# A change to a kernel

A Trainium2 kernel in raw Bass. Each change is traced through the code before it is run; then its result is given, and at the end why.

## The inputs

From the reference program:

~~~python
kernel_name = 'mk_decoder_postln_d2_seqx_r4_792e1f'
~~~

The reference program's inputs, by name, type and shape:

~~~text
x: float32 [8, 256, 256]
ctx_768: float32 [8, 256, 192]
L0_attn_W_qkv: float32 [256, 768]
L0_attn_b_qkv: float32 [768]
L0_attn_W_vconv: float32 [256, 3]
L0_xattn_Wv: float32 [128, 256]
L0_xattn_bv: float32 [128]
L0_xattn_Wt: float32 [128, 192]
L0_xattn_bt: float32 [128]
L0_ffn_w1_w: float32 [1024, 256]
L0_ffn_w1_s: float32 [1024]
L0_ffn_w2_w: float32 [1024, 256]
L0_ffn_w2_s: float32 [1024]
L0_ffn_h1_w: float32 [1024, 1024]
L0_ffn_h1_s: float32 [1024]
L0_ffn_h2_w: float32 [1024, 1024]
L0_ffn_h2_s: float32 [1024]
L0_ffn_w3_w: float32 [256, 1024]
L0_ffn_w3_s: float32 [256]
L1_attn_Wqkv: float32 [768, 256]
L1_attn_bqkv: float32 [768]
L1_attn_Wout: float32 [256, 256]
L1_attn_bout: float32 [256]
L1_attn_proj: float32 [16, 16, 64]
L1_xattn_Wq: float32 [256, 256]
L1_xattn_bq: float32 [256]
L1_xattn_Wk: float32 [192, 256]
L1_xattn_bk: float32 [256]
L1_xattn_Wv: float32 [192, 256]
L1_xattn_bv: float32 [256]
L1_xattn_Wo: float32 [256, 256]
L1_xattn_bo: float32 [256]
L1_ffn_gate_w: float32 [256, 8]
L1_ffn_w1: float32 [8, 256, 1024]
L1_ffn_b1: float32 [8, 1024]
L1_ffn_w2: float32 [8, 1024, 256]
L1_ffn_b2: float32 [8, 256]
~~~

## The kernel

This version passes the check below. Parts that the changes do not touch are left out, as marked.

~~~python
from contextlib import ExitStack
import numpy as np
import concourse.bass as bass
from concourse import mybir
F32 = mybir.dt.float32
F32R = mybir.dt.float32r
U32 = mybir.dt.uint32
ALU = mybir.AluOpType
ACT = mybir.ActivationFunctionType
AX = mybir.AxisListType
P = 128
B, S, D = 8, 256, 256
DC = 192
TT = S // P
NT = B * TT
KC = D // P
CK = DC // 2
HID = 1024
FC = HID // P
NH, DH, M = 16, 16, 64
NE = 8
SB = 512
NSB = B * S // SB
BPS = SB // S
EPS_LN = 1e-5
DELTA = 1e-6
CLAMP = 10000.0
MASKED = -2.0 ** 126
CW = 1024
TOPK = 2
BT = 256
XPB = B * S // BT
NBK = (TOPK * B * S - NE) // BT + NE
NONE = 1 << 20
PAIRS = NH // 2
QUADS = NH // 4
NPIECE = 2 * KC + 2 * FC + 2
BR = BT // P
PAIR = 2
NQ = FC // PAIR
AHEAD = 2
W1C, W2C = KC * HID + FC, FC * D + D
def f(ap):
    return ap.bitcast(F32)
class Line:
    def __init__(self, e, own):
        self.e, self.own, self.n, self.met = e, own, 0, {}
    def wait_ge(self, sem, value):
        if value > self.met.get(id(sem), 0):
            self.e.wait_ge(sem, value)
            self.met[id(sem)] = value
    def mark(self, made):
        made.then_inc(self.own, 1)
        self.n += 1
    def wait_own(self):
        self.wait_ge(self.own, self.n)
class Use:
    def __init__(self, bank, filled, full, drained, turn):
        self.ap, self.filled, self.full, self.drained, self.turn = bank, filled, full, drained, turn
        self.done = turn + 1
def in_rounds(items):
    order = []
    for n, (first, prio, name, args, at) in enumerate(items):
        for step, r in enumerate(range(at) if isinstance(at, int) else at):
            order.append((first + r, prio if isinstance(prio, int) else prio[step], first, n, name, step, args))
    return [x[4:] for x in sorted(order)]
def ab_steps():
    items = [(0, 0, "X", (0,), 1), (5, 0, "RC", (), 1), (0, 0, "WQ", (), 1)]
    items += [(max(0, b - 2), 0, "X", (b,), 1) for b in range(1, B)]
    items += [(4, 0, "P0", (), 1)]
    items += [(1 + b, 1, "A", (b,), 6) for b in range(B)]
    items += [(2, 0, "WB", (), 1)]
    items += [(6 + b, 0, "B", (b,), 7) for b in range(B)]
    return in_rounds(items)
def de_steps():
    items = [(0, 5, "CN", (b,), 1) for b in range(B - BPS, B)]
    for b in range(B):
        d = 4 + PAIRS * b
        e = d + 18
        items.append((d - 4, 5, "XT", (b,), 1))
        items.append((d - 2, 5, "DPRE", (b,), (0, 0, 2)))
        items += [(d - 1 + 2 * i, (3, 2, 4, 3), "QUAD", (b, i), (0, 1, 1, 3)) for i in range(QUADS)]
        items += [(d + 5 + 4 * c, 5, "DDR", (b, c), 1) for c in range(KC)]
        items.append((d + 10, 5, "DFIN", (b,), 4))
        items.append((e - 6, 5, "EPRE", (b,), (0, 1, 2, 7)))
        items += [(e + p, (0, 1, 2), "PAIR", (b, p), (0, 2, 4)) for p in range(PAIRS)]
        items += [(e + 8 + 4 * c, 5, "EDR", (b, c), 1) for c in range(KC)]
        items.append((e + 13, 5, "EFIN", (b,), (0, 1, 2, 4, 4, 5, 7, 8)))
    return in_rounds(items)
def f_steps():
    return in_rounds([(NQ * j + q, 0, "BLK", (j, q), 4 if q == NQ - 1 else 3) for j in range(NBK) for q in range(NQ)])
def g_steps():
    return in_rounds([(b, 0, "SUM", (b,), 3) for b in range(B)])
AB, DE, FS, GS = ab_steps(), de_steps(), f_steps(), g_steps()
def bank_order():
    every, low, held, upper, wide = range(8), range(6), range(6, 8), range(4, 8), range(8, 10)
    out = []
    takes = {("A", 0): "vqk", ("A", 1): "scu", ("A", 2): "p", ("A", 3): "o", ("A", 5): "x",
             ("B", 1): "v", ("B", 2): "n", ("B", 4): "rd", ("B", 6): "x"}
    for name, step, args in AB:
        out += [((name, k, *args), every) for k in takes.get((name, step), "")]
    for s in range(NSB):
        for n in range(4):
            out += [(("C", "g", s, 2 * n + oo, mat), every) for oo in range(2) for mat in range(2)]
        out += [(("C", "h", s, layer, o), every) for layer in range(2) for o in range(FC)]
        out += [(("C", "y", b), every) for b in range(s * BPS, (s + 1) * BPS)]
    for name, step, args in DE:
        if name == "XT":
            out.append((("C", "x", *args), upper))
        elif name == "DPRE":
            out.append((("D", "qkv"[step], *args), upper))
        elif name == "QUAD" and step == 0:
            out.append((("D", "f", *args), wide))
        elif name == "QUAD" and step < 3:
            out.append((("D", "s", *args, step - 1), wide))
        elif name == "QUAD":
            out.append((("D", "a", *args), upper))
        elif name in ("DDR", "EDR"):
            out.append(((name[0], "t", *args), upper))
        elif name == "EPRE" and step:
            out.append((("E", "kqv"[step - 1], *args), upper))
        elif name == "PAIR" and step == 0:
            out.append((("E", "s", *args), wide))
        elif name == "PAIR" and step == 1:
            out += [(("E", "p", *args, i), upper) for i in range(2)]
        elif name == "PAIR" and args[1] % 2:
            out.append((("E", "a", args[0], args[1] // 2), upper))
        elif name in ("DFIN", "EFIN"):
            key = {0: "c", 1: "o", 3: "x", 5: "l", 7: "r"}.get(step)
            out += [((name[0], key, *args), upper)] if key else []
    out += [(("F", "n"), low), (("F", "i"), low), (("F", "x", 0), low)]
    for name, step, (j, q) in FS:
# ... lines 133 to 139 left out
def build(nc, a, out):
    ctx, mid, early, late = ExitStack(), ExitStack(), ExitStack(), ExitStack()
    first_pieces, dw_scope, part, fpart, cpart = (ExitStack() for _ in range(5))
    with ctx:
        def sem(name):
            return ctx.enter_context(nc.semaphore(name))
        def sb(name, shape, dt=F32, scope=ctx, side="left"):
            return scope.enter_context(nc.sbuf_tensor(name, shape, dt, side=side))
        def hilo(name, shape, scope, side="left"):
            return [sb(f"{name}_{n}", shape, F32R, scope, side) for n in ("hi", "lo")]
        def ring(n, make):
            return [make(i) for i in range(n)]
        psum = ctx.enter_context(nc.psum_tensor("bank", [P, 8 * 512], F32))
# ... lines 153 to 155 left out
        for key, group in bank_order():
            stage = "D" if key[:2] == ("C", "x") else key[0]
            if stage in "DF" and stage not in turns_before:
                turns_before[stage] = list(turns)
# ... lines 160 to 170 left out
        iota8 = sb("iota8", [P, NE])
        shares = sb("shares", [P, NT, TOPK])
        before = sb("before", [P, P], F32R)
        ones_r = sb("ones_r", [P, P], F32R)
        seen = sb("seen", [P, NE], F32R)
        codes = sb("codes", [P, NT, TOPK], U32)
        block_no = sb("block_no", [P, NBK])
        row_no = sb("row_no", [P, 1])
        none_t = sb("none", [P, (NE * B * S + BT) // P], U32)
        ln = {k: [(sb(f"ln{k}_stats{i}", [P, TT, 6]), sb(f"ln{k}_mv{i}", [P, TT, 2]), sb(f"ln{k}_rstd{i}", [P, TT]))
                  for i in range(2)] for k in "ABCDE"}
        s_var, s_pow, s_scale, s_x, s_xhi = ({k: sem(f"ln{k}_{n}") for k in "ABCDE" if n != "xhi" or k != "E"}
                                             for n in ("var", "pow", "scale", "x", "xhi"))
        xt_hi = sb("xt_hi", [P, KC, B * S], F32R, mid)
        xt_lo = sb("xt_lo", [P, KC, B * S], F32R, mid)
        resid = ring(3, lambda i: sb(f"resid{i}", [P, TT, D], F32, mid))
        ctx_raw = ring(2, lambda i: sb(f"ctx_raw{i}", [CK, 2, S], F32, mid))
        ctx_t = ring(2, lambda i: hilo(f"ctx{i}", [CK, 2, S], mid))
        stage_room = sb("staging", [P, 2 * KC * 3 * D], F32, mid)
        staging = [stage_room[:, i * KC * 3 * D:(i + 1) * KC * 3 * D] for i in range(2)]
        x_rows = nc.dram_tensor("x_rows", (B * S, D), F32, kind="Internal").ap()
        y_rows = nc.dram_tensor("y_rows", (TOPK * B * S, D), F32, kind="Internal").ap()
        split_qk = ring(2, lambda i: nc.dram_tensor(f"split_qk{i}", (2, 2, 4, 4 * DH, KC * S), F32, kind="Internal").ap())
        slot_codes = nc.dram_tensor("slot_codes", (NE * B * S + BT, 1), U32, kind="Internal").ap()
        def xt(b):
            return [(xt_hi[:, k, b * S:(b + 1) * S], xt_lo[:, k, b * S:(b + 1) * S]) for k in range(KC)]
        def staged(i, source):
            n = int(np.prod(source.shape[1:]))
            return staging[i][0:source.shape[0], 0:n].rearrange("p (a b) -> p a b", a=source.shape[1])
        xraw = ring(2, lambda i: sb(f"xraw{i}", [P, KC, S], F32, early))
        wqkv = hilo("wqkv", [P, KC, 3 * D], early)
        mask_a = sb("mask_a", [P, P], F32, early)
        bqkv = sb("bqkv", [P, 6], F32, early)
        wconv = sb("wconv", [P, KC, 3], F32, early)
        wraw = ring(3, lambda i: sb(f"wraw{i}", [P, CW], F32, first_pieces, "right"))
        wpiece = [hilo("wpiece0", [P, CW], first_pieces, "right")]
        qa = ring(2, lambda i: sb(f"qa{i}", [P, KC, S], F32, early))
        ka = ring(2, lambda i: sb(f"ka{i}", [P, KC, S], F32, early))
        vpad = ring(2, lambda i: sb(f"vpad{i}", [P, KC, S + 2], F32, early))
        uT = ring(2, lambda i: sb(f"uT{i}", [P, KC, S], F32, early))
        cT = ring(2, lambda i: sb(f"cT{i}", [P, KC, S], F32, early))
        utok = ring(2, lambda i: sb(f"utok{i}", [P, TT, D], F32, early))
        ctok = ring(2, lambda i: sb(f"ctok{i}", [P, TT, D], F32, early))
        prob_a = ring(2, lambda i: sb(f"probA{i}", [P, 3 * P], F32, early))
        probt_a = ring(2, lambda i: sb(f"probTA{i}", [P, 3 * P], F32, early))
        small_a = ring(3, lambda i: sb(f"smallA{i}", [P, 16], F32, early))
        ndiag_a = ring(2, lambda i: sb(f"ndiagA{i}", [P, TT, P], F32, early))
        wv_b, wt_b = hilo("bwv", [P, KC, P], early), hilo("bwt", [CK, 2, P], early)
        b_bias = sb("b_bias", [P, 2], F32, early)
        vt = ring(4, lambda i: sb(f"vt{i}", [P, 2, S], F32, early))
        sq = ring(2, lambda i: sb(f"sq{i}", [P, 2, S], F32, early))
        rn = ring(4, lambda i: sb(f"rn{i}", [P, 4], F32, early))
        dgt = ring(2, lambda i: sb(f"dgt{i}", [P, TT, P], F32, early))
        rec = ring(2, lambda i: sb(f"recB{i}", [P, TT, S], F32, early))
        early.close()
        l_ident, l_ab, l_mask, l_wqkv = sem("l_ident"), sem("l_ab"), sem("l_mask"), ring(3, lambda i: sem(f"l_wqkv{i}"))
        l_xt, l_x, l_stage = ring(2, lambda i: sem(f"l_xt{i}")), ring(2, lambda i: sem(f"l_x{i}")), ring(2, lambda i: sem(f"l_stage{i}"))
        l_ctx, l_piece = ring(2, lambda i: sem(f"l_ctx{i}")), ring(3, lambda i: sem(f"l_piece{i}"))
        l_rt, w_empty = sem("l_rt"), sem("w_empty")
        s_xdve, s_xpool, s_wqkv, s_bw, s_before = sem("xdve"), sem("xpool"), sem("wqkv"), sem("bw"), sem("before")
        s_const, s_rtmem, s_none, s_vz = sem("const"), sem("rtmem"), sem("none"), sem("vz")
        s_u, s_conv, s_nm, s_phi = sem("a_u"), sem("a_conv"), sem("a_nm"), sem("a_phi")
        s_ctx, s_rn, s_dg = sem("ctx"), sem("b_rn"), sem("b_dg")
        s_piece = sem("piece")
        scale_a = float(D) ** -0.5
        def third(w, k):
            n = "qkv".index(k) * D
            return w[:, :, n:n + D]
        dw = hilo("dw", [P, KC, 3 * D], dw_scope)
        wpiece += [hilo(f"wpiece{n}", [P, CW], late, "right") for n in (1, 2)]
        hid = ring(2, lambda i: hilo(f"hid{i}", [P, FC, SB], late, "right"))
        hf = ring(2, lambda i: sb(f"hf{i}", [P, SB], F32, late, "right"))
        sg = ring(2, lambda i: sb(f"sg{i}", [P, SB], F32, late, "right"))
        scl = sb("ffn_scales", [P, 4, FC], F32, late, "right")
        s3b = sb("ffn_s3", [P, D], F32, late, "right")
        late.close()
        first_pieces.close()
        l_ffn, s_hid, s_dw = sem("l_ffn"), sem("hid"), sem("dw")
        sbp = lambda name, shape, dt=F32: sb(name, shape, dt, part, "right")
        xd = [sbp(f"xd_{n}", [P, KC, S], F32R) for n in ("hi", "lo")]
        xe = [sbp(f"xe_{n}", [P, KC, S], F32R) for n in ("hi", "lo")]
        v_d = sbp("v_d", [P, TT, NH, 32])
        v_e = ring(2, lambda i: sbp(f"v_e{i}", [P, TT, NH, 32]))
        acc = {k: sbp(f"acc_{k}", [P, 2, S]) for k in "DE"}
        rin2 = {k: sbp(f"rin_{k}", [P, NH]) for k in "DE"}
        ctok2 = {k: sbp(f"ctxtok_{k}", [P, TT, D]) for k in "DE"}
        cT2 = {k: [sbp(f"ctxT_{k}_{n}", [P, KC, S], F32R) for n in ("hi", "lo")] for k in "DE"}
        eq, ek = hilo("eq", [P, KC, D], part, "right"), hilo("ek", [CK, 2, D], part, "right")
        ev, eo = hilo("ev", [CK, 2, D], part, "right"), hilo("eo", [P, KC, D], part, "right")
        ebq, ebk = sbp("ebq", [P, KC]), sbp("ebk", [P, KC])
        ebv, ebo = sbp("ebv", [P, D]), sbp("ebo", [P, D])
        dwo = [sbp(f"dwo_{n}", [P, KC, D], F32R) for n in ("hi", "lo")]
        proj = sbp("proj", [P, PAIRS, P])
        dbias, dbv, dbo = sbp("dbias", [P, 2 * KC]), sbp("dbv", [P, D]), sbp("dbo", [P, D])
        mask_d = sbp("mask_d", [P, 3 * P])
        qk_d = sbp("qkD", [P, KC, 2, S])
        feat = ring(2, lambda i: sbp(f"feat{i}", [P, 2, 2, S]))
        aw = ring(4, lambda i: sbp(f"aw{i}", [P, 2, 3 * P]))
        qk_raw, qk_hi, qk_lo = sbp("qk_raw", [P, KC, S]), sbp("qk_hi", [P, KC, S], F32R), sbp("qk_lo", [P, KC, S], F32R)
        q_e, k_e = ([x[:, i, :].rearrange("p (j s) -> p j s", j=PAIRS) for i in range(2)] for x in (xt_hi, xt_lo))
        top_e = ring(2, lambda i: sbp(f"topE{i}", [P, 2 * TT]))
        low_e = sbp("lowE", [P, 2 * TT])
        shift_e = ring(3, lambda i: sbp(f"shiftE{i}", [P, 2 * TT, S]))
        prob_e = [stage_room[:, i * 4 * S:(i + 1) * 4 * S].rearrange("p (i k s) -> p i k s", i=2, k=TT) for i in range(3)]
        xtf = sbp("xtf", [P, KC, S])
        rt = ring(2, lambda i: sbp(f"route{i}", [P, TT, 13, NE]))
        ridx = ring(2, lambda i: sbp(f"ridx{i}", [P, TT, NE], U32))
        slot = ring(2, lambda i: sbp(f"slot{i}", [P, TT, TOPK], U32))
        both = ring(2, lambda i: sbp(f"both{i}", [P, TT, NE], F32R))
# ... lines 280 to 318 left out
        def product(pe, o, pairs, start=True, stop=True):
            n = len(pairs)
            for i, ((sh, sl), (mh, ml)) in enumerate(pairs):
                pe.e.matmul(o, sl, mh, start=start and i == 0, stop=False)
                pe.e.matmul(o, sh, ml, start=False, stop=False)
                made = pe.e.matmul(o, sh, mh, start=False, stop=stop and i == n - 1)
            return made
        def transposes(pe, parts):
            for dst, src in parts:
                n = src.shape[0]
                made = pe.e.transpose(dst, src, ident[0:n, 0:n])
            return made
        def quarters(ap, tile):
            return [(ap[:, c * S + t * P:c * S + (t + 1) * P], tile[:, t, c * P:(c + 1) * P]) for c in range(KC) for t in range(TT)]
        def ln_stats(dve, fam, b, r):
            stats, mv, rstd = ln[fam][b % 2]
            dve.wait_own()
            for t in range(TT):
                made = dve.e.bn_stats(stats[:, t, :], r[:, t, :])
            dve.mark(made)
            dve.wait_own()
            dve.wait_ge(s_x[fam], b - 1)
            for t in range(TT):
                made = dve.e.bn_aggr(mv[:, t, :], stats[:, t, :])
            dve.mark(made)
            dve.wait_own()
            dve.e.tensor_scalar(rstd[:, :], mv[:, :, 1], EPS_LN, None, ALU.add).then_inc(s_var[fam], 1)
        def ln_pow(pool, fam, b):
            _, _, rstd = ln[fam][b % 2]
            pool.wait_ge(s_const, 1)
            pool.wait_ge(s_var[fam], b + 1)
            pool.e.tensor_tensor(rstd[:, :], rstd[:, :], minus_half[:, 0:TT], ALU.pow).then_inc(s_pow[fam], 1)
        def ln_scale(dve, fam, b):
            _, mv, rstd = ln[fam][b % 2]
            dve.wait_ge(s_pow[fam], b + 1)
            dve.e.scalar_tensor_tensor(out=mv[:, :, 0], in0=mv[:, :, 0], scalar=-1.0, in1=rstd[:, :], op0=ALU.mult,
                                       op1=ALU.mult).then_inc(s_scale[fam], 1)
        def ln_apply(act, fam, k, r):
            _, mv, rstd = ln[fam][k % 2]
            b = k % B
            act.wait_ge(s_scale[fam], k + 1)
            for t in range(TT):
                made = act.e.activation(x_tok[:, b * TT + t, :], r[:, t, :], ACT.Identity, scale=rstd[:, t:t + 1],
                                        bias=mv[:, t, 0:1])
            made.then_inc(s_x[fam], 1)
        def ln_pe(pe, fam, b):
            u = use[fam, "x", b]
            pe.wait_ge(l_ident, 32)
            pe.wait_ge(s_x[fam], b + 1)
            pe.wait_ge(u.drained, u.turn)
            transposes(pe, quarters(u.ap, x_tok[:, b * TT:(b + 1) * TT, :])).then_inc(u.filled, 1)
        def ln_hi(act, fam, b, hi):
            u = use[fam, "x", b]
            act.wait_ge(u.filled, u.full)
            act.e.activation(hi, u.ap[:, :].rearrange("p (c t) -> p c t", c=KC), ACT.Identity).then_inc(s_xhi[fam], 1)
        def ln_lo(dve, fam, b, hi, lo):
            u = use[fam, "x", b]
            dve.wait_ge(s_xhi[fam], b + 1)
            dve.e.tensor_tensor(lo, u.ap[:, :].rearrange("p (c t) -> p c t", c=KC), f(hi), ALU.subtract).then_inc(u.drained, 1)
        def xt_part(x, b):
            return x[:, :, b * S:(b + 1) * S]
        def wait_x(line, b):
            line.wait_ge(*((s_xdve, b + 1) if b < 2 else (s_xpool, b - 1)))
        def wait_xt(line, stage, b):
            u = use[stage, "x", b]
            line.wait_ge(u.drained, u.done)
        def stored(line, n):
            for which in range(2):
                line.wait_ge(w_qk[which], 16 * 8 * ((n + 1 - which) // 2))
        def piece_done(m):
            s, n = divmod(m, NPIECE)
            if n < 4:
                return use["C", "g", s, 2 * n + 1, 1]
            return use["C", "h", s, (n - 4) // FC, (n - 4) % FC] if n < NPIECE - 2 else use["C", "y", s * BPS + BPS - 1]
        def one_hot(line, b):
            r = rt[b % 2]
            oh, idf = r[:, :, 3:5, :], r[:, :, 6, :]
            line.wait_ge(l_rt, 16 * 5)
            line.wait_ge(s_rf, b + 1)
            for t in range(TT):
                for j in range(TOPK):
                    made = line.e.tensor_scalar(oh[:, t, j, :], iota8[:, :], idf[:, t, j:j + 1], None, ALU.is_equal)
            line.mark(made)
            line.wait_own()
            line.e.tensor_tensor(both[b % 2][:, :, :], oh[:, :, 0, :], oh[:, :, 1, :], ALU.add).then_inc(s_rb, 1)
        def set_shares(line, b):
            r = rt[b % 2]
            line.wait_ge(s_rs, b + 1)
            for t in range(TT):
                made = line.e.tensor_scalar(shares[:, b * TT + t, :], r[:, t, 2, 0:TOPK], r[:, t, 5, 3:4], 1.0, ALU.mult, ALU.mult)
            made.then_inc(s_sh, 1)
        def add_seen(line, b):
            u = use["E", "r", b]
            line.wait_ge(u.filled, u.full)
            line.wait_ge(s_seen, b)
            line.wait_ge(s_rb, b + 1)
            line.mark(line.e.tensor_tensor(seen[:, :], f(seen[:, :]), f(both[b % 2][:, 0, :]), ALU.add))
            line.wait_own()
            line.e.tensor_tensor(seen[:, :], f(seen[:, :]), f(both[b % 2][:, 1, :]), ALU.add).then_inc(s_seen, 1)
        def w1_cols(j, q):
            return w1raw[j % 4][:, 0:KC * HID].rearrange("p (k n) -> p k n", k=KC)[:, :, q * PAIR * P:(q + 1) * PAIR * P]
        def w2_cols(j, q):
            return w2raw[j % 4][:, q * PAIR * D:(q + 1) * PAIR * D].rearrange("p (k n) -> p k n", k=PAIR)
        def pool_program(pool):
            def split(pair, raw, done):
                pool.mark(pool.e.tensor_scalar(pair[0], raw, 1.0, 0.0, ALU.mult, ALU.add))
                pool.wait_own()
                pool.e.tensor_tensor(pair[1], raw, f(pair[0]), ALU.subtract).then_inc(done, 1)
            def piece(m):
                pool.wait_ge(l_piece[m % 3], 16 * (m // 3 + 1))
                if m >= 3:
                    old = piece_done(m - 3)
                    pool.wait_ge(old.filled, old.full)
                split([w[:, :] for w in wpiece[m % 3]], wraw[m % 3][:, :], s_piece)
            def context(n):
                pool.wait_ge(l_ctx[n % 2], 16 * (n // 2 + 1))
                if n >= 2:
                    old = use["B", "v", n - 2] if n < B + 2 else use["E", "v", n - 2 - B]
                    pool.wait_ge(old.filled, old.full)
                split([c[:, :, :] for c in ctx_t[n % 2]], ctx_raw[n % 2][:, :, :], s_ctx)
# ... lines 439 to 442 left out
            for name, step, args in AB:
# ... lines 444 to 471 left out
                elif name == "B":
# ... lines 473 to 475 left out
                    elif step == 2:
                        u = use["B", "n", b]
                        pool.wait_ge(u.drained, u.done)
                        pool.e.tensor_tensor(rn[b % 4][:, :], rn[b % 4][:, :], minus_half[:, :], ALU.pow).then_inc(s_rn, 1)
                    elif step == 4:
                        ln_pow(pool, "B", b)
# ... lines 482 to 491 left out
            def add_bias(stage, b, bo, l_bo, n_bo):
                before_it = "C" if stage == "D" else "D"
                old = use[before_it, "x", b]
                pool.wait_ge(l_bo, n_bo)
                pool.wait_ge(s_x[before_it], b + 1)
                pool.wait_ge(old.filled, old.full)
                for t in range(TT):
                    x = x_tok[:, b * TT + t, :]
                    made = pool.e.tensor_tensor(x, x, bo[:, :], ALU.add)
                made.then_inc(s_xb[stage], 1)
# ... lines 502 to 552 left out
            def gather(dst, rows, index, done):
                pool.e.indirect_dma_start(dst, None, rows, bass.IndirectOffsetOnAxis(ap=index, axis=0)).then_inc(done, 16)
            def gather_weights(j):
                pool.wait_ge(s_fw, 1)
                if j >= 4:
                    old = use["F", "h", j - 4, NQ - 1]
                    pool.wait_ge(old.drained, old.done)
                gather(w1raw[j % 4][:, :], a["F_w1"], wrow_i[:, j:j + 1], l_w1[j % 4])
                if j >= 4:
                    old = use["F", "y", j - 4]
                    pool.wait_ge(old.drained, old.done)
                gather(w2raw[j % 4][:, :], a["F_w2"], wrow_i[:, j:j + 1], l_w2[j % 4])
            def gather_x(j):
                pool.wait_ge(s_tok, 1)
                for i in range(2):
                    pool.wait_ge(w_rows[i], 16 * B // 2)
                if j >= 4:
                    old = use["F", "x", j - 4]
                    pool.wait_ge(old.filled, old.full)
                for t in range(BR):
                    gather(xg[j % 4][:, t, :], x_rows, token_i[:, t * NBK + j:t * NBK + j + 1], l_xg[j % 4])
            def split_w(n):
                pool.wait_ge(s_w2hi, n + 1)
                pool.e.tensor_tensor(w2[n % 6][1][:, 1, :], w2_cols(*divmod(n, NQ))[:, 1, :], f(w2[n % 6][0][:, 1, :]),
                                     ALU.subtract).then_inc(s_w2lp, 1)
# ... lines 578 to 607 left out
        def sync_program(sp):
            def load(dst, src, done):
                sp.e.dma_start(dst, src).then_inc(done, 16)
            def piece(m):
                if m >= 3:
                    sp.wait_ge(s_piece, m - 2)
                load(wraw[m % 3][:, :], a["C_w"][m % NPIECE], l_piece[m % 3])
            for name, step, args in AB:
                if name == "X":
                    b, = args
                    if b >= 2:
                        sp.wait_ge(*((s_xdve, b - 1) if b < 4 else (s_xpool, b - 3)))
                    load(xraw[b % 2][:, :, :], a["xT"][:, :, b * S:(b + 1) * S], l_xt[b % 2])
                    if b == 0:
# ... lines 622 to 680 left out
            def stack_heads(b, which):
                n, held = 2 * b + which, split_qk[b % 2][which]
                sp.wait_ge(l_qk[b % 2], 16 * 2 * (b // 2))
                for part, (src, done) in enumerate(((qk_hi, s_qkhi), (qk_lo, s_qklo))):
                    sp.wait_ge(done, n + 1)
                    for r in range(4):
                        if (r // 2 if which else r % 2) == part:
                            for i in range(2):
                                load(held[i, r], f(src[i * 4 * DH:(i + 1) * 4 * DH, :, :]).rearrange("p c s -> p (c s)"), w_qk[which])
                sp.wait_ge(w_qk[which], 16 * 8 * (b + 1))
                if b >= 2:
                    old = use["E", "s", b - 2, PAIRS - 1]
                    sp.wait_ge(old.filled, old.full)
                load(f((q_e if which else k_e)[b % 2]).rearrange("p j s -> p (j s)"),
                     held.rearrange("i r (d j) s -> (i r d) (j s)", j=4), l_qk[b % 2])
            for name, step, args in DE:
# ... lines 697 to 702 left out
                elif name == "EFIN" and step == 4:
                    sp.wait_ge(s_x["E"], b + 1)
                    load(x_rows[b * S:(b + 1) * S, :].rearrange("(t p) d -> p t d", p=P), x_tok[:, b * TT:(b + 1) * TT, :], w_rows[b % 2])
            for i in range(3):
# ... lines 707 to 710 left out
            for name, step, (b,) in GS:
                if step == 2:
                    sp.wait_ge(s_x["C"], B + b + 1)
                    load(out[b * TT:(b + 1) * TT].rearrange("t p d -> p t d"), x_tok[:, b * TT:(b + 1) * TT, :], w_out)
            sp.wait_ge(w_out, 16 * B)
# ... lines 716 to 719 left out
        def tensor_program(pe):
# ... lines 721 to 859 left out
            def drain_heads(stage, b, c):
                u, last = use[stage, "t", b, c], use[stage, "a", b, 2 * c + 1]
                pe.wait_ge(last.drained, last.done)
                pe.wait_ge(u.drained, u.turn)
                into = u.ap[:, :].rearrange("p (t q h) -> p t q h", t=TT, q=2)
                transposes(pe, [(into[:, t, q], acc[stage][:, q, t * P:(t + 1) * P]) for t in range(TT) for q in range(2)]).then_inc(u.filled, 1)
# ... lines 866 to 886 left out
            for name, step, args in DE:
                if name == "XT":
                    ln_pe(pe, "C", *args)
                elif name == "DPRE":
# ... lines 891 to 895 left out
                    if step < 2:
                        for c in range(KC):
                            col = (step * KC + c) * P
                            made = product(pe, u.ap[:, c * S:(c + 1) * S],
                                           [((dw[0][:, i, col:col + P], dw[1][:, i, col:col + P]), (xd[0][:, i, :], xd[1][:, i, :]))
                                            for i in range(KC)])
                    else:
                        for t in range(TT):
                            rows = slice(t * P, (t + 1) * P)
# ... lines 905 to 951 left out
                elif name == "EPRE" and step:
# ... lines 953 to 957 left out
                    if key == "q":
                        wait_xt(pe, "D", b)
                    else:
                        pe.wait_ge(s_ctx, B + b + 1)
                    pe.wait_ge(u.drained, u.turn)
                    for j in range(2):
# ... lines 964 to 968 left out
                        elif key == "k":
                            made = product(pe, u.ap[:, j * S:(j + 1) * S],
                                           [((ek[0][:, i, cols], ek[1][:, i, cols]), (cxh[:, i, :], cxl[:, i, :]))
                                            for i in range(2)])
                        else:
                            made = product(pe, u.ap[:, j * D:(j + 1) * D],
                                           [((cxh[:, i, cols], cxl[:, i, cols]), (ev[0][:, i, :], ev[1][:, i, :]))
# ... lines 976 to 1051 left out
            def block_x(j):
                u = use["F", "x", j]
                pe.wait_ge(l_xg[j % 4], 16 * BR * (j // 4 + 1))
                pe.wait_ge(u.drained, u.turn)
                transposes(pe, [(u.ap[:, c * BT + t * P:c * BT + (t + 1) * P], xg[j % 4][:, t, c * P:(c + 1) * P])
                                for c in range(KC) for t in range(BR)]).then_inc(u.filled, 1)
# ... lines 1058 to 1090 left out
        def scalar_program(act):
            act.wait_ge(s_const, 1)
            act.e.activation(small_a[0][:, 8:12], minus_half[:, :], ACT.Exp)
            for name, step, args in AB:
                if name == "A":
                    b, = args
                    ub = {k: use["A", k, b] for k in "qkvscupo"}
                    if step == 0:
                        act.wait_ge(l_ab, 32)
                        for k in "vqk":
# ... lines 1101 to 1104 left out
                            elif k == "v":
                                act.wait_ge(s_conv, b - 1)
                            else:
                                old = use["A", "s", b - 2]
                                act.wait_ge(old.filled, old.full)
                            for c in range(KC):
                                dst = vpad[b % 2][:, c, 1:S + 1] if k == "v" else (qa if k == "q" else ka)[b % 2][:, c, :]
                                made = act.e.activation(dst, u.ap[:, c * S:(c + 1) * S], ACT.Identity,
                                                        bias=bqkv[:, which * KC + c:which * KC + c + 1])
# ... lines 1114 to 1125 left out
                        if b >= 2:
                            old = use["A", "o", b - 2]
                            act.wait_ge(old.filled, old.full)
                        act.e.activation(ctok[b % 2][:, :, :], ub["c"].ap[:, :].rearrange("p (t d) -> p t d", t=TT),
                                         ACT.Identity).then_inc(ub["c"].drained, 1)
                        act.wait_ge(ub["u"].filled, ub["u"].full)
                        act.e.activation(utok[b % 2][:, :, :], ub["u"].ap[:, :].rearrange("p (t d) -> p t d", t=TT),
                                         ACT.Identity).then_inc(ub["u"].drained, 1)
                    elif step == 2:
                        u = ub["p"]
                        act.wait_ge(u.filled, u.full)
                        if b >= 2:
                            old = use["A", "o", b - 2]
                            act.wait_ge(old.filled, old.full)
                        act.e.activation(probt_a[b % 2][:, :], u.ap[:, 0:3 * P], ACT.Identity).then_inc(s_phi, 1)
                    elif step == 4:
                        ln_apply(act, "A", b, resid[b % 2])
                    elif step == 5:
                        ln_hi(act, "A", b, xt_part(xt_hi, b))
                elif name == "B":
                    b, = args
                    u = use["B", "v", b]
                    if step == 1:
                        halves = [(u.ap[:, i * S:(i + 1) * S], b_bias[:, i:i + 1]) for i in range(2)]
                        act.wait_ge(l_ident, 32)
                        act.wait_ge(u.filled, u.full)
                        if b >= 2:
                            old = use["B", "n", b - 2]
                            act.wait_ge(old.filled, old.full)
                        for i, (ps, bias) in enumerate(halves):
                            act.e.activation(sq[b % 2][:, i, :], ps, ACT.Square, bias=bias)
                        if b >= 4:
                            old = use["B", "d", b - 4]
                            act.wait_ge(old.filled, old.full)
                        for i, (ps, bias) in enumerate(halves):
                            made = act.e.activation(vt[b % 4][:, i, :], ps, ACT.Identity, bias=bias)
                        made.then_inc(u.drained, 1)
                    elif step == 3:
                        act.wait_ge(l_ident, 32)
                        act.wait_ge(s_rn, b + 1)
                        if b >= 2:
                            old = use["B", "r", b - 2]
                            act.wait_ge(old.filled, old.full)
                        for t in range(TT):
                            made = act.e.activation(dgt[b % 2][:, t, :], ident[:, :], ACT.Identity, scale=rn[b % 4][:, TT + t:TT + t + 1])
                        made.then_inc(s_dg, 1)
                    elif step == 4:
                        u = use["B", "r", b]
                        act.wait_ge(u.filled, u.full)
                        act.wait_ge(s_var["B"], b - 1)
                        for t in range(TT):
                            made = act.e.activation(rec[b % 2][:, t, :], u.ap[:, 0:S], ACT.Identity, scale=rn[b % 4][:, t:t + 1])
                        made.then_inc(u.drained, 1)
                    elif step == 5:
                        ln_apply(act, "B", b, resid[2])
                    elif step == 6:
                        ln_hi(act, "B", b, xt_part(xt_hi, b))
            for s in range(NSB):
                act.wait_ge(l_ffn, 32)
                for n in range(4):
                    for b in range((s - 1) * BPS, s * BPS) if s and n == 0 else ():
                        ln_apply(act, "C", b, resid[b % 3])
                    for oo in range(2):
                        o = 2 * n + oo
                        u = use["C", "g", s, o, 0]
                        act.wait_ge(u.filled, u.full)
                        if o >= 2 or s:
                            old = use["C", "g", *divmod(s * FC + o - 2, FC), 1]
                            act.wait_ge(old.drained, old.done)
                        act.e.activation(sg[o % 2][:, :], u.ap[:, :], ACT.Silu, scale=scl[:, 0, o:o + 1]).then_inc(u.drained, 1)
                for layer in range(2):
                    for o in range(FC):
                        u = use["C", "h", s, layer, o]
                        act.wait_ge(u.filled, u.full)
                        act.wait_ge(s_hid, (s * 3 + 1 + layer) * FC + o - 1)
                        act.e.activation(hf[o % 2][:, :], u.ap[:, :], ACT.Gelu, scale=scl[:, 2 + layer, o:o + 1]).then_inc(u.drained, 1)
            def keep_sums(stage, b, i):
                u = use[stage, "a", b, i]
                act.wait_ge(u.filled, u.full)
                if b or i >= 2:
                    old = use[stage, "t", *divmod(b * KC + i // 2 - 1, KC)]
                    act.wait_ge(old.filled, old.full)
                act.e.activation(acc[stage][:, i % 2, :], u.ap[:, 0:S], ACT.Identity).then_inc(u.drained, 1)
            def finish(stage, step, b):
                if step == 0:
                    u = use[stage, "c", b]
                    act.wait_ge(u.filled, u.full)
                    if b:
                        old = use[stage, "o", b - 1]
                        act.wait_ge(old.filled, old.full)
                    act.e.activation(cT2[stage][0][:, :, :], u.ap[:, :].rearrange("p (c s) -> p c s", c=KC),
                                     ACT.Identity).then_inc(s_cthi[stage], 1)
                elif step == 2:
                    ln_apply(act, stage, b, resid[b % 2 if stage == "D" else 2])
            for name, step, args in DE:
                if name == "CN":
                    b, = args
                    ln_apply(act, "C", b, resid[b % 3])
                elif name == "XT":
                    b, = args
                    if b:
                        old = use["D", "v", b - 1]
                        act.wait_ge(old.filled, old.full)
                    ln_hi(act, "C", b, xd[0][:, :, :])
                elif name == "DPRE" and step < 2:
                    b, = args
                    u = use["D", "qk"[step], b]
                    act.wait_ge(l_db, 80)
                    act.wait_ge(u.filled, u.full)
# ... lines 1235 to 1304 left out
            def split_w(n):
                j, q = divmod(n, NQ)
                act.wait_ge(l_w1[j % 4], 16 * (j // 4 + 1))
                if n >= 4:
                    old = use["F", "h", *divmod(n - 4, NQ)]
                    act.wait_ge(old.filled, old.full)
                act.e.activation(w1[n % 4][0][:, :, :], w1_cols(j, q), ACT.Identity).then_inc(s_w1hi, 1)
                act.wait_ge(l_w2[j % 4], 16 * (j // 4 + 1))
                act.wait_ge(s_y, n - 5)
                act.e.activation(w2[n % 6][0][:, :, :], w2_cols(j, q), ACT.Identity).then_inc(s_w2hi, 1)
            def block_x(j):
                u = use["F", "x", j]
                act.wait_ge(u.filled, u.full)
                if j >= 2:
                    old = use["F", "h", j - 2, NQ - 1]
                    act.wait_ge(old.filled, old.full)
                act.e.activation(xgt[j % 2][0][:, :, :], u.ap[:, :].rearrange("p (c t) -> p c t", c=KC), ACT.Identity).then_inc(s_xghi, 1)
# ... lines 1322 to 1339 left out
            for name, step, (b,) in GS:
                if step == 2:
                    ln_apply(act, "C", B + b, x_tok[:, b * TT:(b + 1) * TT, :])
        def vector_program(dve):
            def x_split(b):
                raw = xraw[b % 2]
                hi, lo = (x[:, :, b * S:(b + 1) * S] for x in (xt_hi, xt_lo))
                dve.wait_ge(l_xt[b % 2], 16 * (b // 2 + 1))
                dve.mark(dve.e.tensor_copy(hi, raw[:, :, :]))
                dve.wait_own()
                dve.e.tensor_tensor(lo, raw[:, :, :], f(hi), ALU.subtract).then_inc(s_xdve, 1)
            def w_split(pair, raw, done):
                dve.mark(dve.e.tensor_copy(pair[0], raw))
                dve.wait_own()
                dve.e.tensor_tensor(pair[1], raw, f(pair[0]), ALU.subtract).then_inc(done, 1)
            for name, step, args in AB:
# ... lines 1356 to 1364 left out
                elif name == "A":
                    b, = args
                    ub = {k: use["A", k, b] for k in "qkvscupo"}
                    small = small_a[b % 3]
                    mx, nmx, den, rin = (small[:, 2 * j:2 * j + 2] for j in range(4))
                    if step == 0:
                        vp, u_t, c_t = vpad[b % 2], uT[b % 2], cT[b % 2]
                        for c in range(KC):
                            dve.wait_ge(s_u, KC * b + c + 1)
                            if b >= 2:
                                old = use["A", "c", b - 2]
                                dve.wait_ge(old.filled, old.full)
                            dve.mark(dve.e.scalar_tensor_tensor(out=c_t[:, c, :], in0=vp[:, c, 0:S], scalar=wconv[:, c, 0:1],
                                                                in1=u_t[:, c, :], op0=ALU.mult, op1=ALU.add))
                            dve.wait_own()
                            made = dve.e.scalar_tensor_tensor(out=c_t[:, c, :], in0=vp[:, c, 1:S + 1], scalar=wconv[:, c, 1:2],
                                                              in1=c_t[:, c, :], op0=ALU.mult, op1=ALU.add)
                        made.then_inc(s_conv, 1)
                    elif step == 1:
                        u = ub["s"]
                        dve.wait_ge(u.filled, u.full)
                        dve.e.tensor_reduce(mx[:, 0:1], u.ap[:, 0:P], AX.X, ALU.max)
                        dve.mark(dve.e.tensor_reduce(mx[:, 1:2], u.ap[:, P:3 * P], AX.X, ALU.max))
                        dve.wait_own()
                        dve.e.tensor_scalar(nmx, mx, -scale_a, None, ALU.mult).then_inc(s_nm, 1)
                    elif step == 2:
                        u = ub["p"]
                        dve.wait_ge(l_ident, 32)
                        dve.wait_ge(s_phi, b + 1)
                        if b >= 2:
                            old = use["A", "o", b - 2]
                            dve.wait_ge(old.filled, old.full)
                        dve.e.scalar_tensor_tensor(out=ndiag_a[b % 2][:, :, :], in0=u.ap[:, :].rearrange("p (t k) -> p t k", t=TT)[:, :, 0:P],
                                                   scalar=-1.0, in1=ident[:, None, :].to_broadcast([P, TT, P]), op0=ALU.mult,
                                                   op1=ALU.mult).then_inc(u.drained, 1)
                        dve.wait_ge(ub["s"].drained, ub["s"].done)
                        dve.mark(dve.e.reciprocal(rin, den))
                    elif step == 3:
                        u, r = ub["o"], resid[b % 2]
                        dve.wait_own()
                        dve.wait_ge(u.filled, u.full)
                        dve.wait_ge(l_x[b % 2], 16 * (b // 2 + 1))
                        dve.wait_ge(s_x["A"], b - 1)
                        for t in range(TT):
                            made = dve.e.scalar_tensor_tensor(out=r[:, t, :], in0=u.ap[:, t * D:(t + 1) * D], scalar=rin[:, t:t + 1],
                                                              in1=x_tok[:, b * TT + t, :], op0=ALU.mult, op1=ALU.add)
                        made.then_inc(u.drained, 1)
                        dve.wait_ge(u.drained, u.done)
                        ln_stats(dve, "A", b, r)
                    elif step == 4:
                        ln_scale(dve, "A", b)
                    elif step == 5:
                        ln_lo(dve, "A", b, xt_part(xt_hi, b), xt_part(xt_lo, b))
                elif name == "B":
                    b, = args
                    rnb, recb, r = rn[b % 4], rec[b % 2], resid[2]
                    if step == 2:
                        u = use["B", "n", b]
                        dve.wait_ge(u.filled, u.full)
                        dve.e.tensor_copy(rnb[:, :], u.ap[:, 0:4]).then_inc(u.drained, 1)
                    elif step == 4:
                        ur, ud = use["B", "r", b], use["B", "d", b]
                        dve.wait_ge(ur.drained, ur.done)
                        dve.wait_ge(ud.filled, ud.full)
                        dve.e.scalar_tensor_tensor(out=recb[:, :, :], in0=recb[:, :, :], scalar=1e8,
                                                   in1=ud.ap[:, :].rearrange("p (t s) -> p t s", t=TT), op0=ALU.min,
                                                   op1=ALU.mult).then_inc(ud.drained, 1)
                        dve.wait_ge(ud.drained, ud.done)
                        dve.wait_ge(s_x["A"], b + 1)
                        dve.wait_ge(s_x["B"], b)
                        dve.mark(dve.e.tensor_tensor(r[:, :, :], recb[:, :, :], x_tok[:, b * TT:(b + 1) * TT, :], ALU.add))
                        ln_stats(dve, "B", b, r)
                    elif step == 5:
                        ln_scale(dve, "B", b)
                    elif step == 6:
                        ln_lo(dve, "B", b, xt_part(xt_hi, b), xt_part(xt_lo, b))
            def into_hidden(s, part, o, done):
                hi, lo = hid[part % 2]
                if part == 1:
                    old = use["C", "h", s - 1, 1, FC - 1] if s else None
                elif part == 2:
                    old = use["C", "h", s, 0, FC - 1]
                else:
                    old = use["C", "y", s * BPS - 1] if s else None
                if old:
                    dve.wait_ge(old.filled, old.full)
                dve.wait_ge(done.drained, done.done)
                dve.mark(dve.e.tensor_copy(hi[:, o, :], hf[o % 2][:, :]))
                dve.wait_own()
                dve.e.tensor_tensor(lo[:, o, :], hf[o % 2][:, :], f(hi[:, o, :]), ALU.subtract).then_inc(s_hid, 1)
            wait_xt(dve, "B", B - 1)
            for s in range(NSB):
                seqs = range(s * BPS, (s + 1) * BPS)
                dve.wait_ge(l_ffn, 32)
                for n in range(4):
                    for b in range((s - 1) * BPS, s * BPS) if s and n == 0 else ():
                        ln_scale(dve, "C", b)
                    for oo in range(2):
                        o = 2 * n + oo
                        gate, up = use["C", "g", s, o, 0], use["C", "g", s, o, 1]
                        dve.wait_ge(up.filled, up.full)
                        dve.wait_ge(gate.drained, gate.done)
                        dve.e.scalar_tensor_tensor(out=hf[o % 2][:, :], in0=up.ap[:, :], scalar=scl[:, 1, o:o + 1], in1=sg[o % 2][:, :],
                                                   op0=ALU.mult, op1=ALU.mult).then_inc(up.drained, 1)
                        into_hidden(s, 0, o, up)
                for layer in range(2):
                    for o in range(FC):
                        into_hidden(s, 1 + layer, o, use["C", "h", s, layer, o])
                if s == 0:
                    dve.wait_ge(l_stage[0], 32)
                    w_split([w[:, :, :] for w in dw], staged(0, a["D_w"]), s_dw)
                for b in seqs:
                    u, r = use["C", "y", b], resid[b % 3]
                    dve.wait_ge(u.filled, u.full)
                    dve.wait_ge(s_x["C"], b - 2)
                    for t in range(TT):
                        made = dve.e.tensor_tensor(r[:, t, :], u.ap[:, t * D:(t + 1) * D], s3b[:, :], ALU.mult)
                    made.then_inc(u.drained, 1)
                    dve.wait_ge(u.drained, u.done)
                    dve.wait_ge(s_x["B"], b + 1)
                    dve.mark(dve.e.tensor_tensor(r[:, :, :], r[:, :, :], x_tok[:, b * TT:(b + 1) * TT, :], ALU.add))
                    ln_stats(dve, "C", b, r)
            def values(stage, b, v, bias, last):
                u = use[stage, "v", b]
                if last:
                    dve.wait_ge(last.filled, last.full)
                dve.wait_ge(s_vone, 4)
                dve.wait_ge(u.filled, u.full)
                for t in range(TT):
                    made = dve.e.tensor_tensor(v[:, t, :, 0:DH], u.ap[:, t * D:(t + 1) * D].rearrange("p (h d) -> p h d", d=DH),
                                               bias[:, :].rearrange("p (h d) -> p h d", d=DH), ALU.add)
                made.then_inc(u.drained, 1)
# ... lines 1497 to 1517 left out
            def finish(stage, step, b):
# ... lines 1519 to 1524 left out
                elif step == 1:
                    u, r = use[stage, "o", b], resid[b % 2 if stage == "D" else 2]
                    dve.wait_ge(u.filled, u.full)
                    dve.wait_ge(s_xb[stage], b + 1)
                    dve.wait_ge(s_x["C"], B)
                    dve.wait_ge(s_x[stage], b - 1 if stage == "D" else b)
                    dve.e.tensor_tensor(r[:, :, :], u.ap[:, :].rearrange("p (t d) -> p t d", t=TT), x_tok[:, b * TT:(b + 1) * TT, :],
                                        ALU.add).then_inc(u.drained, 1)
# ... lines 1533 to 1536 left out
            for name, step, args in DE:
# ... lines 1538 to 1541 left out
                elif name == "DPRE" and step == 2:
                    b, = args
                    dve.wait_ge(l_db, 80)
                    values("D", b, v_d, dbv, use["D", "a", b - 1, QUADS - 1] if b else None)
                elif name == "QUAD" and step in (1, 2):
                    b, i = args
# ... lines 1548 to 1561 left out
                elif name == "EPRE" and step == 3:
                    b, = args
                    dve.wait_ge(l_eb, 64)
                    values("E", b, v_e[b % 2], ebv, use["E", "a", b - 2, QUADS - 1] if b >= 2 else None)
                elif name == "PAIR" and step == 0:
                    b, p = args
# ... lines 1568 to 1684 left out
            def split_w(n):
                j, q = divmod(n, NQ)
                dve.wait_ge(s_w1hi, n + 1)
                dve.e.tensor_tensor(w1[n % 4][1][:, :, :], w1_cols(j, q), f(w1[n % 4][0][:, :, :]), ALU.subtract).then_inc(s_w1lo, 1)
                dve.wait_ge(s_w2hi, n + 1)
                dve.e.tensor_tensor(w2[n % 6][1][:, 0, :], w2_cols(j, q)[:, 0, :], f(w2[n % 6][0][:, 0, :]),
                                    ALU.subtract).then_inc(s_w2lo, 1)
            def block_x(j):
                u = use["F", "x", j]
                dve.wait_ge(s_xghi, j + 1)
                dve.e.tensor_tensor(xgt[j % 2][1][:, :, :], u.ap[:, :].rearrange("p (c t) -> p c t", c=KC), f(xgt[j % 2][0][:, :, :]),
                                    ALU.subtract).then_inc(u.drained, 1)
# ... lines 1697 to 1719 left out
            for name, step, (b,) in GS:
                if step == 0:
                    dve.wait_ge(l_yc[b], 32)
                    dve.wait_ge(s_x["E"], b + 1)
                    dve.wait_ge(s_sh, B)
                    for k in range(TOPK):
# ... lines 1726 to 1736 left out
        def _(e):
            tensor_program(Line(e, own["pe"]))
        @block.scalar
        def _(e):
            scalar_program(Line(e, own["act"]))
        @block.vector
        def _(e):
            vector_program(Line(e, own["dve"]))
        @block.gpsimd
        def _(e):
            pool_program(Line(e, own["pool"]))
        @block.sync
        def _(e):
            sync_program(Line(e, None))
def kernel(**inputs):
    import concourse.bacc as _bacc
    from concourse.bass_utils import run_bass_kernel_spmd as _run
    g = {k: np.asarray(v) for k, v in inputs.items()}
    def rows(w, n=P):
        return w.reshape(w.shape[0] // n, n, *w.shape[1:]).swapaxes(0, 1)
    def cols(v):
        return v.reshape(-1, P).T
    def wide(v):
        return np.broadcast_to(v, (P, v.shape[0]))
# ... lines 1761 to 1812 left out
    nc = _bacc.Bacc("TRN2", target_bir_lowering=False, num_devices=1)
    arrays = {f"in_{k}": np.ascontiguousarray(v) for k, v in laid.items()}
    aps = {k: nc.dram_tensor(f"in_{k}", arrays[f"in_{k}"].shape, mybir.dt.from_np(arrays[f"in_{k}"].dtype),
                             kind="ExternalInput").ap() for k in laid}
    out = nc.dram_tensor("out_x", (NT, P, D), F32, kind="ExternalOutput").ap()
# ... lines 1818 to 1821 left out
~~~

## The check

Each version is built for the chip and then run in the instruction-level simulator with its race detector on. The run must end, and the outputs must be finite and agree with the reference within bounds. A version can fail by a data race, a semaphore race, a deadlock, NaN or inf, wrong values, a read of memory that it has not written, or a refusal by the build. The simulator fills memory that was never written with NaN and refuses most reads of bytes that still belong to an earlier tile. The race detector takes semaphore waits and drains, with what follows from them, as order. Queue order serves between TensorE's matmuls and transposes, except in the row-tile case below; on another engine it does not order a compute instruction's write after an earlier compute instruction's read, whatever the distance. It also counts as data races, when nothing orders them, two engines on one PSUM bank and 32-partition quadrant, reads included; two matmuls from different row tiles of one tiling mode into one bank and quadrant; and two Pool instructions in which different Q7 cores both read or both write the same 16 partitions, the cores being counted from each operand's start partition. A wait on an engine's compute instruction covers its earlier compute instructions. Most reads of SBUF or PSUM bytes last written under another tensor's name are refused, padding included.

## Change 1, to the kernel above

~~~diff
--- before.py
+++ after.py
@@ -70,7 +70,8 @@
     items += [(4, 0, "P0", (), 1)]
     items += [(1 + b, 1, "A", (b,), 6) for b in range(B)]
     items += [(2, 0, "WB", (), 1)]
-    items += [(6 + b, 0, "B", (b,), 7) for b in range(B)]
+    items += [(6 + b, 0, "B", (b,), 7) if b < B - 3 else
+              (6 + b, (0, 0, 0, 3, 0, 0, 4), "B", (b,), (0, 1, 2, 2, 3, 4, 4)) for b in range(B)]
     return in_rounds(items)
 def de_steps():
     items = [(0, 5, "CN", (b,), 1) for b in range(B - BPS, B)]
@@ -222,6 +223,7 @@
         rn = ring(4, lambda i: sb(f"rn{i}", [P, 4], F32, early))
         dgt = ring(2, lambda i: sb(f"dgt{i}", [P, TT, P], F32, early))
         rec = ring(2, lambda i: sb(f"recB{i}", [P, TT, S], F32, early))
+        resid_b = [resid[2], sb("residB", [P, TT, D], F32, early)]
         early.close()
         l_ident, l_ab, l_mask, l_wqkv = sem("l_ident"), sem("l_ab"), sem("l_mask"), ring(3, lambda i: sem(f"l_wqkv{i}"))
         l_xt, l_x, l_stage = ring(2, lambda i: sem(f"l_xt{i}")), ring(2, lambda i: sem(f"l_x{i}")), ring(2, lambda i: sem(f"l_stage{i}"))
@@ -1177,7 +1179,7 @@
                             made = act.e.activation(rec[b % 2][:, t, :], u.ap[:, 0:S], ACT.Identity, scale=rn[b % 4][:, t:t + 1])
                         made.then_inc(u.drained, 1)
                     elif step == 5:
-                        ln_apply(act, "B", b, resid[2])
+                        ln_apply(act, "B", b, resid_b[b % 2])
                     elif step == 6:
                         ln_hi(act, "B", b, xt_part(xt_hi, b))
             for s in range(NSB):
@@ -1417,7 +1419,7 @@
                         ln_lo(dve, "A", b, xt_part(xt_hi, b), xt_part(xt_lo, b))
                 elif name == "B":
                     b, = args
-                    rnb, recb, r = rn[b % 4], rec[b % 2], resid[2]
+                    rnb, recb, r = rn[b % 4], rec[b % 2], resid_b[b % 2]
                     if step == 2:
                         u = use["B", "n", b]
                         dve.wait_ge(u.filled, u.full)
@@ -1431,7 +1433,7 @@
                                                    op1=ALU.mult).then_inc(ud.drained, 1)
                         dve.wait_ge(ud.drained, ud.done)
                         dve.wait_ge(s_x["A"], b + 1)
-                        dve.wait_ge(s_x["B"], b)
+                        dve.wait_ge(s_x["B"], b - 1)
                         dve.mark(dve.e.tensor_tensor(r[:, :, :], recb[:, :, :], x_tok[:, b * TT:(b + 1) * TT, :], ALU.add))
                         ln_stats(dve, "B", b, r)
                     elif step == 5:
~~~

### Trace

1. Hunks in order.
   - `ab_steps`: B items b=5,6,7 get rounds (0,1,2,2,3,4,4) and priorities (0,0,0,3,0,0,4). This reorders the AB programs of PE, ACT, DVE and Pool and the takes in `bank_order`.
   - `resid_b`: even b uses `resid[2]`, odd b uses a new `residB`, [P, TT, D] F32 in `early`, 2048 B per partition.
   - ACT `ln_apply` and DVE step 4 now use `resid_b[b % 2]`.
   - The DVE wait before the residual write drops from `s_x["B"] >= b` to `>= b - 1`.

2. Rounds. b=4 keeps 10..16. b=5 gets 11,12,13,13,14,15,15. b=6 gets 12,13,14,14,15,16,16. b=7 gets 13,14,15,15,16,17,17. Steps 0 to 5 stay in order of b: step 3 of b=4 and b=5 are both in round 13 with priorities 0 and 3; step 4 are both in round 14 and step 5 both in round 15, ordered by `first`. Step 6 does not: b=5 is in round 15 with priority 4, b=4 in round 16. So x(5) runs before x(4) on every engine.

3. Does that swap break the counter `s_xhi["B"]`? ACT has 4 increments from b=0..3, and `ln_hi(5)` makes 5. DVE's `ln_lo(5)` waits for 6. The next ACT item is `ln_hi(4)`, giving 6. It needs PE's `ln_pe(4)`, whose `s_x >= 5` is already met, and a free bank. Once 6 arrives both hi halves are complete; `ln_lo(4)` needs 5, already met in `Line.met`. The swap makes the wait too strong, never too weak.

4. Can that stronger wait deadlock? The bank chooser is left out. If it takes the oldest of eight banks, the takes before x(4), going back, are x5, n7, d6, r6, x3, v7, n6, d5. d5 is drained by DVE step 4 of b=5 in round 14, ahead of the stalled `ln_lo(5)`. x(5) follows r5, drained by ACT in round 14. Later, r7 follows n6, d7 follows v7, x6 follows x3 and x7 follows r6, all drained by earlier items. `bank_order` walks the same AB list, so the turns move too.

5. Is `resid_b` reused too early? At b=5 DVE writes `residB`, last read by `ln_apply(3)`. The wait is `s_x["B"] >= 4`, so b=0..3 are applied. Step 5 of b=3 is in round 14 with first=9, ahead of step 4 of b=5. b=6 waits for 5, and step 5 of b=4 in round 15 precedes it. b=7 waits for 6, supplied in round 15. The write is guarded and can proceed.

6. LayerNorm scratch is `ln["B"][b % 2]`. With steps 4 of b=4 and b=5 adjacent, parities 0 and 1 hold them. `bn_aggr` waits `s_x >= b - 1`, exactly two back; `stats` is reread behind `wait_own`. `s_var`, `s_pow` and `s_scale` all rise in order of b.

7. Other rings.
   - `rec[b % 2]`: ACT waits `s_var["B"] >= b - 1`, after the residual add of b-2.
   - `dgt[b % 2]`: at b=5 in round 13 ACT waits `use["B","r",3].filled`, and r(3) comes earlier in that round. b=6 waits for r(4), priority 0 against 3 in round 14. b=7 waits for r(5), round 14. The PE lines reading `dgt` are left out; one 256-wide result scaled per t fits r reading it.
   - `sq` waits n(b-2) and `vt` waits d(b-4); for b=7, rounds 13 against 14 in both cases.
   - `rn[b % 4]` at b=7: the n(7) result needs ACT step 1 in round 14, after ACT read slot 3 for b=3 in round 13.

8. Does `x_tok` arrive in time? Step 4 of b waits `s_x["A"] >= b + 1`; A's step 4 is in round 5+b, B's in 9+b or later.

9. Space and overlay. `early` was about 76632 B and becomes 78680. With about 63488 for `mid` and about 20 KB for `ctx`, the left side ends near 162 KB, while `first_pieces` takes 20480 on the right, so it fits below 208 KiB. `wpiece1/2` lie at about 176128..192512, clear of `residB`. `hid` overlays its area, but DVE writes `hid` only after `wait_xt(dve, "B", B - 1)`, a chain through `ln_pe(7)` and `s_x["B"] >= 8`, past the last read of `residB`.

10. C stage. DVE writes `resid[2]` for b=2 after that same wait, which covers `ln_apply(6)`. New operands have the old shape and dtype in SBUF, so they are legal, and each is written by DVE under its name before ACT reads it.

11. Nothing found fails. The riskiest change is the inverted step 6 of b=4 and b=5, closed by `dve.wait_ge(s_xhi[fam], b + 1)` waiting for 6 while ACT's next item supplies it. The shortened residual wait is matched by the second buffer. Remaining doubt is in the unprinted PE and bank lines; the forecast is a pass.

Verdict before the run: it passes the check (chance of passing: 84 in 100).

### Result

The version passed the check. It also gave the right result on a Trainium2 chip.

## Why change 1 passed

A near version deadlocked:

~~~text
DeadlockException: Deadlock detected!
simulate(): machine quiescent with 27 timeline(s) still parked — deadlock:
  core 0 I-10011: parked on SemWait { wait: SyncWait { sync_type: semaphore, id: 181, ant_name: Some("b_rn"), wait_mode: sem_ge_imm, wait_value: Some(7), wait_reg: None }, receive_overhead_ns: 8 }
  core 0 I-12289: parked on SemWait { wait: SyncWait { sync_type: semaphore, id: 140, ant_name: Some("lnB_x"), wait_mode: sem_ge_imm, wait_value: Some(5), wait_reg: None }, receive_overhead_ns: 7 }
[cut]
~~~

From that version to this one:

~~~diff
--- before.py
+++ after.py
@@ -224,4 +224,5 @@
         dgt = ring(2, lambda i: sb(f"dgt{i}", [P, TT, P], F32, early))
         rec = ring(2, lambda i: sb(f"recB{i}", [P, TT, S], F32, early))
+        resid_b = [resid[2], sb("residB", [P, TT, D], F32, early)]
         early.close()
         l_ident, l_ab, l_mask, l_wqkv = sem("l_ident"), sem("l_ab"), sem("l_mask"), ring(3, lambda i: sem(f"l_wqkv{i}"))
@@ -1179,5 +1180,5 @@
                         made.then_inc(u.drained, 1)
                     elif step == 5:
-                        ln_apply(act, "B", b, resid[2])
+                        ln_apply(act, "B", b, resid_b[b % 2])
                     elif step == 6:
                         ln_hi(act, "B", b, xt_part(xt_hi, b))
@@ -1419,5 +1420,5 @@
                 elif name == "B":
                     b, = args
-                    rnb, recb, r = rn[b % 4], rec[b % 2], resid[2]
+                    rnb, recb, r = rn[b % 4], rec[b % 2], resid_b[b % 2]
                     if step == 2:
                         u = use["B", "n", b]
@@ -1433,5 +1434,5 @@
                         dve.wait_ge(ud.drained, ud.done)
                         dve.wait_ge(s_x["A"], b + 1)
-                        dve.wait_ge(s_x["B"], b)
+                        dve.wait_ge(s_x["B"], b - 1)
                         dve.mark(dve.e.tensor_tensor(r[:, :, :], recb[:, :, :], x_tok[:, b * TT:(b + 1) * TT, :], ALU.add))
                         ln_stats(dve, "B", b, r)
~~~

The delicate place is DVE step 4 of b=5. The new rounds put it in round 14, while `ln_scale(dve, "B", 4)` comes in round 15. With one buffer, DVE must wait for `s_x["B"] >= 5`. That fifth increment is ACT's `ln_apply` for b=4, which waits for `s_scale["B"] >= 5`, supplied only by that later DVE instruction. DVE would wait on its own future.

The near version did so: its parked wait on `lnB_x` has value 5. The parked wait on `b_rn` with value 7 is likely ACT at step 3 of b=6. The Pool power for b=6 needs DVE's `tensor_copy` of n(6), which is queued behind the stuck step.

Here `dve.wait_ge(s_x["B"], b - 1)` asks only for 4. ACT supplies that from b=3, whose `ln_scale` stands in round 14 before DVE step 4 of b=5. Likewise b=6 needs 5 and b=7 needs 6, both supplied in round 15 by items that stand ahead. The weaker wait is safe because `resid_b[b % 2]` returns to a buffer only after two sequences.

The deciding rule comes from the code: an engine's program must not wait for an increment that depends on its own later instruction.

The trace in hindsight. The forecast was right. Step 5 decided it: it matched the shortened wait to the second buffer and checked the supply of 4, 5 and 6. The recount confirms 76632 and 78680 bytes for `early`, and 63488 for `mid`. Step 11 ranks the inverted step 6 as riskiest, while the near run shows that the sharper risk was the old wait under the new rounds. That self-wait is never spelled out, though step 5's ordering excludes it here. Step 4 rests on a guess about the bank chooser, and step 7 on unprinted PE lines for `dgt`. The pass shows that neither broke this version under the check.

To carry over. When a pipeline's steps are moved closer together, place each buffer-reuse wait beside the engine's own later instruction that its increment depends on. If that instruction now comes after the wait and the new order is to stay, the buffer needs another slot and the wait a matching distance.
